# Slot counts of the value projection in the software-pipelined attention phase, under a fixed TensorE order

A Trainium2 kernel in Tile, reviewed for correctness before it was run.

## The reference

~~~python
import numpy as np
import jax
import jax.numpy as jnp
def _softmax(x, axis=-1):
    return jax.nn.softmax(x, axis=axis)
def _gelu(x):
    return jax.nn.gelu(x, approximate=True)
def _silu(x):
    return jax.nn.silu(x)
def _sigmoid(x):
    return jax.nn.sigmoid(x)
def _layernorm(x, axis=-1, eps=1e-05):
    m = jnp.mean(x, axis=axis, keepdims=True)
    v = jnp.var(x, axis=axis, keepdims=True)
    return (x - m) / jnp.sqrt(v + eps)
def _scatter_add(tgt, idx, src, axis=0):
    return tgt.at[idx].add(src)
def _segment_sum(src, seg, n):
    return jax.ops.segment_sum(src, seg, n)
kernel_name = 'mk_macaron_d2_jaxref_r8_bc55f7'
def setup_inputs(seed: int=0):
    np.random.seed(seed)
    _w = jnp.asarray
    def _L0_attn_setup():
        import jax, jax.numpy as jnp
        import numpy as np
        DIM = 128
        HEADS = 16
        DIM_HEAD = 64
        INNER = HEADS * DIM_HEAD
        EPS = 1e-10
        def safe_softmax(s):
            m = jnp.max(s, axis=-1, keepdims=True)
            e = jnp.exp(s - m)
            return e / (jnp.sum(e, axis=-1, keepdims=True) + EPS)
        key = jax.random.key(seed)
        ks = jax.random.split(key, 6)
        B, N = (4, 256)
        x = jax.random.normal(ks[0], (B, N, DIM), dtype=jnp.float32)
        s_in = 1.0 / np.sqrt(DIM)
        s_inner = 1.0 / np.sqrt(INNER)
        Wq = jax.random.uniform(ks[1], (INNER, DIM), jnp.float32, -s_in, s_in)
        Wk = jax.random.uniform(ks[2], (INNER, DIM), jnp.float32, -s_in, s_in)
        Wv = jax.random.uniform(ks[3], (INNER, DIM), jnp.float32, -s_in, s_in)
        Wo = jax.random.uniform(ks[4], (DIM, INNER), jnp.float32, -s_inner, s_inner)
        bo = jax.random.uniform(ks[5], (DIM,), jnp.float32, -s_inner, s_inner)
        return {'x': x, 'Wq': Wq, 'Wk': Wk, 'Wv': Wv, 'Wo': Wo, 'bo': bo}
    _L0_attn_in = _L0_attn_setup()
    def _L0_ffn_setup():
        import jax, jax.numpy as jnp
        import numpy as np
        BLOCK = 16
        _GRID = jnp.array([0.0, 0.5, 1.0, 1.5, 2.0, 3.0, 4.0, 6.0], dtype=jnp.float32)
        _MID = jnp.array([0.25, 0.75, 1.25, 1.75, 2.5, 3.5, 5.0], dtype=jnp.float32)
        def fp4_quant_dequant(x):
            shape = x.shape
            xb = x.reshape(shape[:-1] + (shape[-1] // BLOCK, BLOCK))
            scale = jnp.max(jnp.abs(xb), axis=-1, keepdims=True) / 6.0
            scale = jnp.maximum(scale, jnp.float32(1e-12))
            xn = xb / scale
            idx = jnp.searchsorted(_MID, jnp.abs(xn))
            q = _GRID[idx] * jnp.sign(xn) * scale
            return q.reshape(shape)
        def fp4_linear(x, w):
            xq = fp4_quant_dequant(x)
            wq = fp4_quant_dequant(w)
            return jnp.einsum('bsk,nk->bsn', xq, wq)
        key = jax.random.key(seed)
        k1, k2, k3, k4 = jax.random.split(key, 4)
        H, I = (128, 352)
        x = jax.random.normal(k1, (4, 512, H), dtype=jnp.float32)
        w_gate = jax.random.normal(k2, (I, H), dtype=jnp.float32) * 0.02
        w_up = jax.random.normal(k3, (I, H), dtype=jnp.float32) * 0.02
        w_down = jax.random.normal(k4, (H, I), dtype=jnp.float32) * 0.02
        return {'x': x, 'w_gate': w_gate, 'w_up': w_up, 'w_down': w_down}
    _L0_ffn_in = _L0_ffn_setup()
    def _L1_attn_setup():
        import jax, jax.numpy as jnp
        import numpy as np
        DIM = 128
        DEPTH = 6
        LN_EPS = 1e-05
        def _layernorm(x, gamma, beta):
            mu = jnp.mean(x, axis=-1, keepdims=True)
            var = jnp.mean(jnp.square(x - mu), axis=-1, keepdims=True)
            return (x - mu) * jax.lax.rsqrt(var + LN_EPS) * gamma + beta
        key = jax.random.key(seed)
        ks = jax.random.split(key, 6)
        b, n, d = (4, 256, DIM)
        x = jax.random.normal(ks[0], (b, n, d), dtype=jnp.float32)
        w_qkv = jax.random.normal(ks[1], (DEPTH, d, 3 * d), dtype=jnp.float32) * 0.02
        w_out = jax.random.normal(ks[2], (DEPTH, d, d), dtype=jnp.float32) * 0.02
        b_out = jnp.zeros((DEPTH, d), dtype=jnp.float32)
        gamma = jnp.ones((DEPTH, d), dtype=jnp.float32)
        beta = jnp.zeros((DEPTH, d), dtype=jnp.float32)
        return {'x': x, 'w_qkv': w_qkv, 'w_out': w_out, 'b_out': b_out, 'gamma': gamma, 'beta': beta}
    _L1_attn_in = _L1_attn_setup()
    def _L1_ffn_setup():
        import jax, jax.numpy as jnp
        import numpy as np
        B, S, D = (4, 128, 128)
        E, K = (8, 2)
        H = 2 * D
        key = jax.random.key(seed)
        ks = jax.random.split(key, 5)
        x = jax.random.normal(ks[0], (B, S, D), dtype=jnp.float32)
        Wg = jax.random.normal(ks[1], (E, D), dtype=jnp.float32) * 0.02
        W1 = jax.random.normal(ks[2], (E, H, D), dtype=jnp.float32) * 0.02
        W2 = jax.random.normal(ks[3], (E, H, D), dtype=jnp.float32) * 0.02
        W3 = jax.random.normal(ks[4], (E, D, H), dtype=jnp.float32) * 0.02
        return {'x': x, 'Wg': Wg, 'W1': W1, 'W2': W2, 'W3': W3}
    _L1_ffn_in = _L1_ffn_setup()
    _d = {'L0_attn_x': _L0_attn_in['x'], 'L0_attn_Wq': _L0_attn_in['Wq'], 'L0_attn_Wk': _L0_attn_in['Wk'], 'L0_attn_Wv': _L0_attn_in['Wv'], 'L0_attn_Wo': _L0_attn_in['Wo'], 'L0_attn_bo': _L0_attn_in['bo'], 'L0_ffn_w_gate': _L0_ffn_in['w_gate'], 'L0_ffn_w_up': _L0_ffn_in['w_up'], 'L0_ffn_w_down': _L0_ffn_in['w_down'], 'L1_attn_w_qkv': _L1_attn_in['w_qkv'], 'L1_attn_w_out': _L1_attn_in['w_out'], 'L1_attn_b_out': _L1_attn_in['b_out'], 'L1_attn_gamma': _L1_attn_in['gamma'], 'L1_attn_beta': _L1_attn_in['beta'], 'L1_ffn_Wg': _L1_ffn_in['Wg'], 'L1_ffn_W1': _L1_ffn_in['W1'], 'L1_ffn_W2': _L1_ffn_in['W2'], 'L1_ffn_W3': _L1_ffn_in['W3']}
    _x0 = _d['L0_attn_x']
    _d['L0_attn_x'] = jax.random.normal(jax.random.fold_in(jax.random.key(seed), 1), (8, 512, 128), dtype=_x0.dtype)
    del _x0
    return _d
def reference(L0_attn_x, L0_attn_Wq, L0_attn_Wk, L0_attn_Wv, L0_attn_Wo, L0_attn_bo, L0_ffn_w_gate, L0_ffn_w_up, L0_ffn_w_down, L1_attn_w_qkv, L1_attn_w_out, L1_attn_b_out, L1_attn_gamma, L1_attn_beta, L1_ffn_Wg, L1_ffn_W1, L1_ffn_W2, L1_ffn_W3):
    def _L0_attn_ref(x, Wq, Wk, Wv, Wo, bo):
        import jax, jax.numpy as jnp
        import numpy as np
        DIM = 128
        HEADS = 16
        DIM_HEAD = 64
        INNER = HEADS * DIM_HEAD
        EPS = 1e-10
        def safe_softmax(s):
            m = jnp.max(s, axis=-1, keepdims=True)
            e = jnp.exp(s - m)
            return e / (jnp.sum(e, axis=-1, keepdims=True) + EPS)
        B, N, _ = x.shape
        scale = DIM_HEAD ** (-0.5)
        def split_heads(t):
            return t.reshape(B, N, HEADS, DIM_HEAD).transpose(0, 2, 1, 3)
        q = split_heads(x @ Wq.T)
        k = split_heads(x @ Wk.T)
        v = split_heads(x @ Wv.T)
        sim = jnp.einsum('bhid,bhjd->bhij', q, k) * scale
        attn = safe_softmax(sim)
        out = jnp.einsum('bhij,bhjd->bhid', attn, v)
        out = out.transpose(0, 2, 1, 3).reshape(B, N, INNER)
        return out @ Wo.T + bo
    def _L0_ffn_ref(x, w_gate, w_up, w_down):
        import jax, jax.numpy as jnp
        import numpy as np
        BLOCK = 16
        _GRID = jnp.array([0.0, 0.5, 1.0, 1.5, 2.0, 3.0, 4.0, 6.0], dtype=jnp.float32)
        _MID = jnp.array([0.25, 0.75, 1.25, 1.75, 2.5, 3.5, 5.0], dtype=jnp.float32)
        def fp4_quant_dequant(x):
            shape = x.shape
            xb = x.reshape(shape[:-1] + (shape[-1] // BLOCK, BLOCK))
            scale = jnp.max(jnp.abs(xb), axis=-1, keepdims=True) / 6.0
            scale = jnp.maximum(scale, jnp.float32(1e-12))
            xn = xb / scale
            idx = jnp.searchsorted(_MID, jnp.abs(xn))
            q = _GRID[idx] * jnp.sign(xn) * scale
            return q.reshape(shape)
        def fp4_linear(x, w):
            xq = fp4_quant_dequant(x)
            wq = fp4_quant_dequant(w)
            return jnp.einsum('bsk,nk->bsn', xq, wq)
        gate = fp4_linear(x, w_gate)
        y = fp4_linear(x, w_up)
        h = jax.nn.silu(gate) * y
        return fp4_linear(h, w_down)
    def _L1_attn_ref(x, w_qkv, w_out, b_out, gamma, beta):
        import jax, jax.numpy as jnp
        import numpy as np
        DIM = 128
        DEPTH = 6
        LN_EPS = 1e-05
        def _layernorm(x, gamma, beta):
            mu = jnp.mean(x, axis=-1, keepdims=True)
            var = jnp.mean(jnp.square(x - mu), axis=-1, keepdims=True)
            return (x - mu) * jax.lax.rsqrt(var + LN_EPS) * gamma + beta
        depth = w_qkv.shape[0]
        for l in range(depth):
            residual = x
            h = _layernorm(x, gamma[l], beta[l])
            qkv = h @ w_qkv[l]
            q, k, v = jnp.split(qkv, 3, axis=-1)
            q = jax.nn.softmax(q, axis=1)
            k = jax.nn.softmax(k, axis=2)
            context = jnp.einsum('bic,bjc->bij', k, v)
            out = jnp.einsum('bic,bij->bjc', q, context)
            out = out @ w_out[l] + b_out[l]
            x = out + residual
        return x
    def _L1_ffn_ref(x, Wg, W1, W2, W3):
        import jax, jax.numpy as jnp
        import numpy as np
        B, S, D = (4, 128, 128)
        E, K = (8, 2)
        H = 2 * D
        gate_out = jnp.einsum('bsd,ed->bse', x, Wg)
        top_v, top_i = jax.lax.top_k(gate_out, K)
        probs = jax.nn.softmax(top_v, axis=-1)
        out = jnp.zeros_like(x)
        for e in range(E):
            w_e = jnp.sum(probs * (top_i == e), axis=-1)
            h1 = jnp.einsum('bsd,hd->bsh', x, W1[e])
            h2 = jnp.einsum('bsd,hd->bsh', x, W2[e])
            g = h1 * jax.nn.sigmoid(h1) * h2
            y = jnp.einsum('bsh,dh->bsd', g, W3[e])
            out = out + y * w_e[..., None]
        return out
    x = L0_attn_x
    x = x + 0.5 * _L0_ffn_ref(_layernorm(x, axis=-1), L0_ffn_w_gate, L0_ffn_w_up, L0_ffn_w_down)
    x = x + _L0_attn_ref(_layernorm(x, axis=-1), L0_attn_Wq, L0_attn_Wk, L0_attn_Wv, L0_attn_Wo, L0_attn_bo)
    x = x + 0.5 * _L0_ffn_ref(_layernorm(x, axis=-1), L0_ffn_w_gate, L0_ffn_w_up, L0_ffn_w_down)
    x = x + 0.5 * _L1_ffn_ref(_layernorm(x, axis=-1), L1_ffn_Wg, L1_ffn_W1, L1_ffn_W2, L1_ffn_W3)
    x = x + _L1_attn_ref(_layernorm(x, axis=-1), L1_attn_w_qkv, L1_attn_w_out, L1_attn_b_out, L1_attn_gamma, L1_attn_beta)
    x = x + 0.5 * _L1_ffn_ref(_layernorm(x, axis=-1), L1_ffn_Wg, L1_ffn_W1, L1_ffn_W2, L1_ffn_W3)
    return x
_drawn_inputs = setup_inputs
def setup_inputs(seed=0):
    import zlib
    import numpy as np
    out = dict(_drawn_inputs(seed))
    spreads = {'L1_attn_b_out': (0.0, 0.1), 'L1_attn_gamma': (1.0, 0.6), 'L1_attn_beta': (0.0, 0.8)}
    factors = {'L0_attn_Wq': 5.1,
     'L0_attn_Wk': 5.061,
     'L0_attn_Wv': 3.155,
     'L0_attn_Wo': 3.175,
     'L0_attn_bo': 2.81,
     'L0_ffn_w_gate': 5.691,
     'L0_ffn_w_up': 5.532,
     'L0_ffn_w_down': 5.553,
     'L1_attn_w_qkv': 8.0,
     'L1_attn_w_out': 8.0,
     'L1_ffn_Wg': 8.0,
     'L1_ffn_W1': 8.0,
     'L1_ffn_W2': 8.0,
     'L1_ffn_W3': 8.0}
    for name, (base, spread) in spreads.items():
        noise = np.random.default_rng([zlib.crc32(name.encode()), seed]).standard_normal(out[name].shape)
        drawn = base * np.exp(spread * noise) if base else spread * noise
        out[name] = jnp.asarray(drawn.astype(out[name].dtype))
    for name, factor in factors.items():
        out[name] = (out[name] * factor).astype(out[name].dtype)
    return out
~~~

## The kernel before

This version deadlocked:

~~~text
DeadlockException: Deadlock detected!
Tile xh_4870 (needed by I-4871, InstTensorScalarPtr from kernel.py::125) is waiting for a slot of tag 'xh' (without tag= or offset=, a tile's tag is its name) of pool 'norm' (bufs=3); all of that tag's slots are held by xh_1832, xh_2832, xh_3832.
Tile v_1324 (needed by I-1325, InstTensorCopy from kernel.py::278) is waiting for a slot of tag 'v' (without tag= or offset=, a tile's tag is its name) of pool 'a_sb' (bufs=2); all of that tag's slots are held by v_1159, v_1222.
Tile pr_1343 (needed by I-1344, InstMatmult from kernel.py::132) is waiting for a slot of tag 'misc' of pool 'misc' (bufs=1); all of that tag's slots are held by pv_1319.
Tile wide_1460 (needed by I-1461, InstTensorCopy from kernel.py::329) is waiting for a slot of tag 'wide' (without tag= or offset=, a tile's tag is its name) of pool 'a_sb' (bufs=1); all of that tag's slots are held by wide_1341.
If the tiles on a line above must be live at the same time, raise bufs= for their tag or give some of them another tag.
  line 625, in kernel: with tile.TileContext(nc) as tc:
~~~

~~~python
from contextlib import ExitStack
import concourse.bass as bass
from concourse import mybir
from concourse._compat import with_exitstack
from concourse.masks import make_identity
F32 = mybir.dt.float32
I32 = mybir.dt.int32
AF = mybir.ActivationFunctionType
ALU = mybir.AluOpType
AX = mybir.AxisListType
PSUM = bass.MemoryType.PSUM
P = 128
D = 128
NB = 8
TT = 512
NC = TT // P
GT = 4
HEADS, DH = 16, 64
NPAIR = HEADS // 2
FI = 352
FK = [(0, 128), (128, 128), (256, 96)]
BLOCK = 16
E = 8
HID = 256
DEPTH = 6
EPS = 1e-5
EXP_BITS = 0x7F800000
MAGIC = 1.5 * 2.0**22
TOWARD_ZERO = 1.0 - 2.0**-23
@with_exitstack
def macaron_kernel(
    ctx: ExitStack,
    tc,
    x_in: bass.AP,
    wqT: bass.AP,
    wkT: bass.AP,
    wvT: bass.AP,
    woT: bass.AP,
    bo: bass.AP,
    w_gate: bass.AP,
    w_up: bass.AP,
    w_down: bass.AP,
    w_qkv: bass.AP,
    w_vT: bass.AP,
    w_out: bass.AP,
    b_out: bass.AP,
    gammaT: bass.AP,
    betaT: bass.AP,
    wgT: bass.AP,
    w1T: bass.AP,
    w2T: bass.AP,
    w3T: bass.AP,
    out: bass.AP,
):
    nc = tc.nc
    const = ctx.enter_context(tc.tile_pool(name="const", bufs=1))
    stat = ctx.enter_context(tc.tile_pool(name="stat", bufs=2))
    norm = ctx.enter_context(tc.tile_pool(name="norm", bufs=3))
    route = ctx.enter_context(tc.tile_pool(name="route", bufs=2))
    misc = ctx.enter_context(tc.tile_pool(name="misc", bufs=1, space=PSUM))
    ident = const.tile([P, P], F32, name="ident")
    make_identity(nc, ident)
    eps = const.tile([P, 1], F32, name="eps")
    nc.vector.memset(eps, EPS)
    idx8 = const.tile([P, E], F32, name="idx8")
    for e in range(E):
        nc.vector.memset(idx8[:, e : e + 1], float(e - E))
    xs = []
    for t in range(NB):
        xt = const.tile([P, NC, D], F32, name=f"x{t}", tag=f"x{t}")
        xs.append(xt)
    def load_x(t):
        nc.sync.dma_start(xs[t], x_in[t].rearrange("(c p) d -> p c d", p=P))
    load_x(0)
    NW = 3 * P + 3 * P + FI
    wraw = const.tile([P, NW], F32, name="wraw")
    nc.vector.memset(wraw[:, 2 * P : 3 * P], 0.0)
    nc.vector.memset(wraw[:, 5 * P : 6 * P], 0.0)
    for i, w in enumerate((w_gate, w_up)):
        for r, (k0, kn) in enumerate(FK):
            col = (3 * i + r) * P
            nc.scalar.dma_start(wraw[:kn, col : col + P], w[k0 : k0 + kn, :])
    nc.scalar.dma_start(wraw[:, 6 * P :], w_down)
    for t in range(1, NB):
        load_x(t)
    def load(name, shape, src, engine):
        w = const.tile(shape, F32, name=name, tag=name)
        engine.dma_start(w, src)
        return w
    wq_sb = load("wq_sb", [P, HEADS * DH], wqT, nc.sync)
    wk_sb = load("wk_sb", [P, HEADS * DH], wkT, nc.sync)
    wv_sb = load("wv_sb", [P, HEADS * DH], wvT, nc.sync)
    wo_sb = load("wo_sb", [P, NPAIR, D], woT.rearrange("(k p) m -> p k m", p=P), nc.sync)
    bo_sb = load("bo_sb", [P, D], bo.partition_broadcast(P), nc.sync)
    wg_sb = load("wg_sb", [P, E], wgT, nc.sync)
    w1_sb = load("w1_sb", [P, E, HID], w1T, nc.sync)
    w2_sb = load("w2_sb", [P, E, HID], w2T, nc.sync)
    w3_sb = load(
        "w3_sb", [P, E, HID // P, D], w3T.rearrange("e (k p) d -> p e k d", p=P), nc.sync
    )
    wqkv_sb = load("wqkv_sb", [P, DEPTH, 2 * D], w_qkv[:, :, : 2 * D].rearrange("l d c -> d l c"), nc.sync)
    wvT_sb = load("wvT_sb", [P, DEPTH, D], w_vT.rearrange("l d c -> d l c"), nc.sync)
    wout_sb = load("wout_sb", [P, DEPTH, D], w_out.rearrange("l d c -> d l c"), nc.sync)
    bout_sb = load("bout_sb", [P, DEPTH, D], b_out.partition_broadcast(P), nc.sync)
    gamma_sb = load("gamma_sb", [P, DEPTH], gammaT, nc.sync)
    beta_sb = load("beta_sb", [P, DEPTH], betaT, nc.sync)
    def ln_stats(tiles):
        n = len(tiles) * NC
        st = stat.tile([P, n, 6], F32, name="st", tag="st")
        mv = stat.tile([P, n, 2], F32, name="mv", tag="mv", bufs=3)
        for i, xt in enumerate(tiles):
            for c in range(NC):
                nc.vector.bn_stats(st[:, i * NC + c, :], xt[:, c, :])
        for i in range(n):
            nc.vector.bn_aggr(mv[:, i, :], st[:, i, :])
        sd = stat.tile([P, n], F32, name="sd", tag="sd")
        nc.scalar.activation(sd, mv[:, :, 1], AF.Sqrt, bias=eps)
        rstd = stat.tile([P, n], F32, name="rstd", tag="rstd", bufs=3)
        nc.vector.reciprocal(rstd, sd)
        return mv, rstd
    def ln_apply(dst, xt, stats, i):
        mv, rstd = stats
        for c in range(NC):
            k = i * NC + c
            nc.vector.tensor_scalar(
                dst[:, c, :], xt[:, c, :], mv[:, k, 0:1], rstd[:, k : k + 1],
                ALU.subtract, ALU.mult,
            )
    def transpose4(src, name):
        ps = misc.tile([P, TT], F32, name=name, tag="misc")
        for c in range(NC):
            nc.tensor.transpose(ps[:, c * P : (c + 1) * P], src[:, c, :], ident)
        return ps
    def ln_transposed(dst, xt, stats, i):
        xh = norm.tile([P, NC, D], F32, name="xh", tag="xh")
        ln_apply(xh, xt, stats, i)
        ps = transpose4(xh, "xhT")
        nc.scalar.copy(dst, ps)
    def quantize(pool, src, tag, n):
        nb = n // BLOCK
        bc = [P, nb, BLOCK]
        def blocks(t):
            return t.rearrange("p (n k) -> p n k", k=BLOCK)
        sc = pool.tile([P, nb], F32, name=f"{tag}_sc", tag=f"{tag}_sc")
        nc.vector.tensor_reduce(sc, blocks(src), AX.X, ALU.max, apply_absolute_value=True)
        nc.vector.tensor_scalar(sc, sc, 1.0 / 6.0, 1e-12, ALU.mult, ALU.max)
        rs = pool.tile([P, nb], F32, name=f"{tag}_rs", tag=f"{tag}_rs")
        nc.vector.reciprocal(rs, sc)
        xn = pool.tile([P, n], F32, name=f"{tag}_xn", tag=f"{tag}_xn")
        nc.vector.tensor_tensor(blocks(xn), blocks(src), rs[:, :, None].to_broadcast(bc), ALU.mult)
        mg = pool.tile([P, n], F32, name=f"{tag}_mg", tag=f"{tag}_mg")
        nc.vector.tensor_scalar(
            mg.bitcast(I32), xn.bitcast(I32), EXP_BITS, None, ALU.bitwise_and
        )
        nc.vector.tensor_scalar(mg, mg, 1.0, MAGIC, ALU.max, ALU.mult)
        nc.vector.scalar_tensor_tensor(xn, xn, TOWARD_ZERO, mg, ALU.mult, ALU.add)
        nc.vector.tensor_tensor(xn, xn, mg, ALU.subtract)
        xq = pool.tile([P, n], F32, name=f"{tag}_xq", tag=f"{tag}_xq")
        nc.gpsimd.tensor_tensor(blocks(xq), blocks(xn), sc[:, :, None].to_broadcast(bc), ALU.mult)
        return xq
    wgu = const.tile([P, 2, FI], F32, name="wgu")
    wdn = const.tile([P, 3, D], F32, name="wdn")
    with tc.tile_pool(name="wq4", bufs=1) as wpool:
        wq4 = quantize(wpool, wraw, "w4", NW)
        for i in range(2):
            ps = misc.tile([P, TT], F32, name="wT", tag="misc")
            for r, (k0, kn) in enumerate(FK):
                col = (3 * i + r) * P
                nc.tensor.transpose(
                    ps[:, k0 : k0 + kn], wq4[:kn, col : col + P], ident[:kn, :kn]
                )
            nc.scalar.copy(wgu[:, i, :], ps[:, :FI])
        ps = misc.tile([P, TT], F32, name="wdT", tag="misc")
        for r, (k0, kn) in enumerate(FK):
            nc.tensor.transpose(
                ps[:kn, r * D : (r + 1) * D], wq4[:, 6 * P + k0 : 6 * P + k0 + kn], ident
            )
        nc.scalar.copy(wdn[:, 0:2, :].rearrange("p r d -> p (r d)"), ps[:, : 2 * D])
        nc.scalar.copy(wdn[:96, 2, :], ps[:96, 2 * D : 3 * D])
    def ffn4(ph):
        with tc.tile_pool(name=f"f{ph}_sb", bufs=2) as sb, tc.tile_pool(
            name=f"f{ph}_gu", bufs=2, space=PSUM
        ) as ps_gu, tc.tile_pool(name=f"f{ph}_t", bufs=3, space=PSUM) as ps_t:
            stats = {}
            def hidden(t):
                if t % GT == 0:
                    stats[t // GT] = ln_stats(xs[t : t + GT])
                xh = norm.tile([P, NC, D], F32, name="xh", tag="xh")
                ln_apply(xh, xs[t], stats[t // GT], t % GT)
                xq = quantize(sb, xh.rearrange("p c d -> p (c d)"), "x4", NC * D)
                pst = ps_t.tile([P, TT], F32, name="xqT_ps", tag="t")
                for c in range(NC):
                    nc.tensor.transpose(
                        pst[:, c * P : (c + 1) * P], xq[:, c * D : (c + 1) * D], ident
                    )
                xqT = sb.tile([P, TT], F32, name="xqT", tag="xqT")
                nc.scalar.copy(xqT, pst)
                h = sb.tile([P, NC, FI], F32, name="h", tag="h")
                for c in range(NC):
                    pg = ps_gu.tile([P, FI], F32, name="pg", tag="pg")
                    pu = ps_gu.tile([P, FI], F32, name="pu", tag="pu")
                    lhsT = xqT[:, c * P : (c + 1) * P]
                    nc.tensor.matmul(pg, lhsT, wgu[:, 0, :], start=True, stop=True)
                    nc.tensor.matmul(pu, lhsT, wgu[:, 1, :], start=True, stop=True)
                    sg = sb.tile([P, FI], F32, name="sg", tag="sg")
                    nc.scalar.activation(sg, pg, AF.Silu)
                    nc.vector.tensor_tensor(h[:, c, :], sg, pu, ALU.mult)
                return h
            def down(t, h):
                hq = quantize(sb, h.rearrange("p c f -> p (c f)"), "h4", NC * FI)
                hqT = sb.tile([P, 3, TT], F32, name="hqT", tag="hqT")
                for r, (k0, kn) in enumerate(FK):
                    pst = ps_t.tile([P, TT], F32, name="hqT_ps", tag="t")
                    for c in range(NC):
                        nc.tensor.transpose(
                            pst[:kn, c * P : (c + 1) * P],
                            hq[:, c * FI + k0 : c * FI + k0 + kn],
                            ident,
                        )
                    nc.scalar.copy(hqT[:kn, r, :], pst[:kn, :])
                py = ps_t.tile([P, NC, D], F32, name="py", tag="t")
                for c in range(NC):
                    for r, (k0, kn) in enumerate(FK):
                        nc.tensor.matmul(
                            py[:, c, :],
                            hqT[:kn, r, c * P : (c + 1) * P],
                            wdn[:kn, r, :],
                            start=(r == 0),
                            stop=(r == 2),
                        )
                nc.vector.scalar_tensor_tensor(xs[t], py, 0.5, xs[t], ALU.mult, ALU.add)
            h = hidden(0)
            for t in range(NB):
                ahead = hidden(t + 1) if t + 1 < NB else None
                down(t, h)
                h = ahead
    def attention():
        scale = DH**-0.5
        with tc.tile_pool(name="a_sb", bufs=2) as sb, tc.tile_pool(
            name="a_sc", bufs=2, space=PSUM
        ) as ps_s, tc.tile_pool(name="a_pt", bufs=2, space=PSUM) as ps_p, tc.tile_pool(
            name="a_o", bufs=1, space=PSUM
        ) as ps_o:
            stats, hTs, oTs = {}, {}, {}
            qTs, kTs, vs, pos, sums, rs = {}, {}, {}, {}, {}, {}
            probs, probsT = {}, {}
            NPT = NB * NPAIR
            def prepare(b):
                if b % GT == 0:
                    stats[b // GT] = ln_stats(xs[b : b + GT])
                hTs[b] = sb.tile([P, TT], F32, name="hT", tag="hT")
                ln_transposed(hTs[b], xs[b], stats[b // GT], b % GT)
                nc.gpsimd.tensor_tensor(
                    xs[b], xs[b], bo_sb[:, None, :].to_broadcast([P, NC, D]), ALU.add
                )
                oTs[b] = sb.tile([P, NPAIR, TT], F32, name="oT", tag="oT")
            def cols(g):
                return slice(g % NPAIR * P, (g % NPAIR + 1) * P)
            def project_q(g):
                ps = misc.tile([P, TT], F32, name="pq", tag="misc")
                nc.tensor.matmul(ps, wq_sb[:, cols(g)], hTs[g // NPAIR], start=True, stop=True)
                qTs[g] = sb.tile([P, TT], F32, name="qT", tag="qT")
                nc.scalar.mul(qTs[g], ps, scale)
            def project_k(g):
                ps = misc.tile([P, TT], F32, name="pk", tag="misc")
                nc.tensor.matmul(ps, wk_sb[:, cols(g)], hTs[g // NPAIR], start=True, stop=True)
                kTs[g] = sb.tile([P, TT], F32, name="kT", tag="kT")
                nc.scalar.copy(kTs[g], ps)
            def project_v(g):
                ps = misc.tile([P, NC, P], F32, name="pv", tag="misc")
                hT = hTs[g // NPAIR]
                for c in range(NC):
                    nc.tensor.matmul(
                        ps[:, c, :], hT[:, c * P : (c + 1) * P], wv_sb[:, cols(g)],
                        start=True, stop=True,
                    )
                vs[g] = sb.tile([P, NC, P], F32, name="v", tag="v")
                nc.scalar.copy(vs[g], ps)
            def scores(g, c):
                if c == 0:
                    sums[g] = sb.tile([P, NC * 2], F32, name="sums", tag="sums")
                ps = ps_s.tile([P, 2, TT], F32, name="pS", tag="pS")
                for j in range(2):
                    rows = slice(j * DH, (j + 1) * DH)
                    nc.tensor.matmul(
                        ps[:, j, :], qTs[g][rows, c * P : (c + 1) * P], kTs[g][rows, :],
                        start=True, stop=True,
                    )
                probs[g, c] = ps
            def softmax(g, c):
                ps = probs[g, c]
                nmax = sb.tile([P, 2], F32, name="nmax", tag="nmax", bufs=4)
                nc.vector.tensor_reduce(nmax, ps, AX.X, ALU.max, negate=True)
                pe = sb.tile([P, 2, TT], F32, name="pe", tag="pe", bufs=3)
                for j in range(2):
                    nc.scalar.activation(
                        pe[:, j, :], ps[:, j, :], AF.Exp, bias=nmax[:, j : j + 1],
                        accum_out=sums[g][:, 2 * c + j : 2 * c + j + 1],
                    )
                probs[g, c] = pe
            def transposes(g, c):
                if c == 0:
                    probsT[g] = sb.tile([P, 2, NC, TT], F32, name="aT", tag="aT")
                pe = probs.pop((g, c))
                for j in range(2):
                    ps = ps_p.tile([P, NC, P], F32, name="pT", tag="pT")
                    for k in range(NC):
                        nc.tensor.transpose(ps[:, k, :], pe[:, j, k * P : (k + 1) * P], ident)
                    dst = probsT[g][:, j, :, c * P : (c + 1) * P]
                    if j == 1 and c == 3:
                        nc.scalar.copy(dst, ps)
                    else:
                        nc.vector.tensor_copy(dst, ps)
            def times_v(g, ks):
                if ks[0] == 0:
                    pos[g] = ps_o.tile([P, TT], F32, name="po", tag="po")
                for k in ks:
                    for j in range(2):
                        rows = slice(j * DH, (j + 1) * DH)
                        nc.tensor.matmul(
                            pos[g][rows, :], vs[g][:, k, rows], probsT[g][:, j, k, :],
                            start=(k == 0), stop=(k == NC - 1),
                        )
            def spread(g):
                rsum = sb.tile([P, NC * 2], F32, name="rsum", tag="rsum")
                nc.vector.tensor_scalar(rsum, sums.pop(g), 1e-10, None, ALU.add)
                nc.vector.reciprocal(rsum, rsum)
                wide = sb.tile([P, NC, P], F32, name="wide", tag="wide", bufs=1)
                nc.gpsimd.tensor_copy(
                    wide.rearrange("p c (j d) -> p (c j) d", d=DH),
                    rsum[:, :, None].to_broadcast([P, NC * 2, DH]),
                )
                ps = transpose4(wide, "pr")
                rs[g] = sb.tile([P, TT], F32, name="r", tag="r", bufs=1)
                nc.scalar.copy(rs[g], ps)
            def finish(g):
                b, pr = divmod(g, NPAIR)
                del probsT[g]
                nc.vector.tensor_tensor(oTs[b][:, pr, :], pos.pop(g), rs.pop(g), ALU.mult)
            def project_out(b):
                py = misc.tile([P, NC, D], F32, name="py", tag="misc")
                for c in range(NC):
                    for k in range(NPAIR):
                        nc.tensor.matmul(
                            py[:, c, :], oTs[b][:, k, c * P : (c + 1) * P], wo_sb[:, k, :],
                            start=(k == 0), stop=(k == NPAIR - 1),
                        )
                nc.vector.tensor_tensor(xs[b], py, xs[b], ALU.add)
            prepare(0)
            project_q(0)
            project_k(0)
            project_v(0)
            pe_order = ExitStack()
            pe_order.enter_context(tc.manual_schedule(engines={mybir.EngineType.PE}))
            for g in range(NPT + 1):
                new, old, nxt = g < NPT, g > 0, g + 1 < NPT
                if new:
                    scores(g, 0)
                    scores(g, 1)
                    softmax(g, 0)
                    softmax(g, 1)
                if old:
                    transposes(g - 1, 2)
                if nxt:
                    project_q(g + 1)
                if old:
                    transposes(g - 1, 3)
                if nxt:
                    project_k(g + 1)
                if old:
                    times_v(g - 1, (0, 1))
                if new:
                    scores(g, 2)
                    scores(g, 3)
                    softmax(g, 2)
                    softmax(g, 3)
                    transposes(g, 0)
                if nxt:
                    project_v(g + 1)
                if new:
                    transposes(g, 1)
                if old:
                    spread(g - 1)
                    times_v(g - 1, (2, 3))
                    finish(g - 1)
                    if g % NPAIR == 0:
                        project_out(g // NPAIR - 1)
                if g % NPAIR == NPAIR - 3 and g // NPAIR + 1 < NB:
                    prepare(g // NPAIR + 1)
            pe_order.close()
    def first_max(G, n, m, oh):
        bc = [P, n, E]
        idx = idx8[:, None, :].to_broadcast(bc)
        nc.vector.tensor_reduce(m, G, AX.X, ALU.max)
        nc.vector.tensor_tensor(oh, G, m[:, :, None].to_broadcast(bc), ALU.is_equal)
        nc.vector.tensor_tensor(oh, oh, idx, ALU.mult)
        first = route.tile([P, n], F32, name="first", tag="first")
        nc.vector.tensor_reduce(first, oh, AX.X, ALU.min)
        nc.vector.tensor_tensor(oh, idx, first[:, :, None].to_broadcast(bc), ALU.is_equal)
    def moe_route(tiles):
        n = len(tiles) * NC
        bc = [P, n, E]
        stats = ln_stats(tiles)
        hT = route.tile([P, len(tiles), TT], F32, name="mhT", tag="mhT")
        for i, xt in enumerate(tiles):
            ln_transposed(hT[:, i, :], xt, stats, i)
        pg = misc.tile([P, n, E], F32, name="pgate", tag="misc")
        for k in range(n):
            i, c = divmod(k, NC)
            nc.tensor.matmul(
                pg[:, k, :], hT[:, i, c * P : (c + 1) * P], wg_sb, start=True, stop=True
            )
        G = route.tile(bc, F32, name="G", tag="G")
        nc.vector.tensor_copy(G, pg)
        m1 = route.tile([P, n], F32, name="m1", tag="m1")
        m2 = route.tile([P, n], F32, name="m2", tag="m2")
        oh1 = route.tile(bc, F32, name="oh1", tag="oh1")
        oh2 = route.tile(bc, F32, name="oh2", tag="oh2")
        first_max(G, n, m1, oh1)
        nc.vector.scalar_tensor_tensor(G, oh1, -3.0e38, G, ALU.mult, ALU.add)
        first_max(G, n, m2, oh2)
        nc.vector.tensor_tensor(m2, m2, m1, ALU.subtract)
        nc.scalar.activation(m2, m2, AF.Exp)
        nc.vector.tensor_scalar(m1, m2, 1.0, None, ALU.add)
        nc.vector.reciprocal(m1, m1)
        nc.vector.tensor_scalar(m1, m1, 0.5, None, ALU.mult)
        nc.vector.tensor_tensor(m2, m2, m1, ALU.mult)
        w = route.tile(bc, F32, name="wexp", tag="wexp")
        nc.vector.tensor_tensor(w, oh1, m1[:, :, None].to_broadcast(bc), ALU.mult)
        nc.vector.tensor_tensor(oh2, oh2, m2[:, :, None].to_broadcast(bc), ALU.mult)
        nc.vector.tensor_tensor(w, w, oh2, ALU.add)
        return hT, w
    def moe(ph, last):
        NH = HID // P
        with tc.tile_pool(name=f"m{ph}_sb", bufs=3) as sb, tc.tile_pool(
            name=f"m{ph}_h", bufs=2, space=PSUM
        ) as ps_h, tc.tile_pool(name=f"m{ph}_y", bufs=2, space=PSUM) as ps_y:
            def hidden(rhs, e):
                gT = sb.tile([P, NH, TT], F32, name="gT", tag="gT")
                for k in range(NH):
                    cols = slice(k * P, (k + 1) * P)
                    p1 = ps_h.tile([P, TT], F32, name="p1", tag="p1")
                    nc.tensor.matmul(p1, w1_sb[:, e, cols], rhs, start=True, stop=True)
                    p2 = ps_h.tile([P, TT], F32, name="p2", tag="p2")
                    nc.tensor.matmul(p2, w2_sb[:, e, cols], rhs, start=True, stop=True)
                    s = sb.tile([P, TT], F32, name="s", tag="s")
                    nc.scalar.activation(s, p1, AF.Silu)
                    nc.vector.tensor_tensor(gT[:, k, :], s, p2, ALU.mult)
                return gT
            def combine(t, e, gT, w):
                xt = xs[t]
                py = ps_y.tile([P, NC, D], F32, name="pym", tag="pym")
                for c in range(NC):
                    for k in range(NH):
                        nc.tensor.matmul(
                            py[:, c, :], gT[:, k, c * P : (c + 1) * P], w3_sb[:, e, k, :],
                            start=(k == 0), stop=(k == NH - 1),
                        )
                for c in range(NC):
                    kc = (t % GT) * NC + c
                    nc.vector.scalar_tensor_tensor(
                        xt[:, c, :], py[:, c, :], w[:, kc, e : e + 1], xt[:, c, :],
                        ALU.mult, ALU.add,
                    )
                if last and e == E - 1:
                    nc.sync.dma_start(out[t].rearrange("(c p) d -> p c d", p=P), xt)
            behind = None
            for t in range(NB):
                if t % GT == 0:
                    hT, w = moe_route(xs[t : t + GT])
                for e in range(E):
                    hidden_done = hidden(hT[:, t % GT, :], e)
                    if behind is not None:
                        combine(*behind)
                    behind = (t, e, hidden_done, w)
            combine(*behind)
    def linear_attention():
        with tc.tile_pool(name="l_y", bufs=1) as ypool, tc.tile_pool(
            name="l_sb", bufs=6
        ) as sb, tc.tile_pool(name="l_big", bufs=5, space=PSUM) as ps_b, tc.tile_pool(
            name="l_small", bufs=2, space=PSUM
        ) as ps_m:
            def layer(l, batches, ys):
                wq_l = wqkv_sb[:, l, 0:D]
                wk_l = wqkv_sb[:, l, D : 2 * D]
                stats = ln_stats([ys[b] for b in batches])
                hTs, eqs, rqs, eks, rks, ms = [], [], [], [], [], []
                for i, b in enumerate(batches):
                    y = ys[b]
                    xh = norm.tile([P, NC, D], F32, name="xh", tag="xh")
                    ln_apply(xh, y, stats, i)
                    ph = ps_b.tile([P, TT], F32, name="ph", tag="big")
                    for c in range(NC):
                        nc.tensor.transpose(ph[:, c * P : (c + 1) * P], xh[:, c, :], ident)
                    hT = sb.tile([P, TT], F32, name="lhT", tag="hT")
                    nc.scalar.activation(
                        hT, ph, AF.Identity,
                        scale=gamma_sb[:, l : l + 1], bias=beta_sb[:, l : l + 1],
                    )
                    hTs.append(hT)
                    nc.gpsimd.tensor_tensor(
                        y, y, bout_sb[:, l, None, :].to_broadcast([P, NC, D]), ALU.add
                    )
                for hT in hTs:
                    pq = ps_b.tile([P, TT], F32, name="lpq", tag="big")
                    nc.tensor.matmul(pq, wq_l, hT, start=True, stop=True)
                    nmq = sb.tile([P, 1], F32, name="nmq", tag="nmq")
                    nc.vector.tensor_reduce(nmq, pq, AX.X, ALU.max, negate=True)
                    eq = sb.tile([P, TT], F32, name="eq", tag="eq")
                    sq = sb.tile([P, 1], F32, name="sq", tag="sq")
                    nc.scalar.activation(eq, pq, AF.Exp, bias=nmq, accum_out=sq)
                    rq = sb.tile([P, 1], F32, name="rq", tag="rq")
                    nc.vector.reciprocal(rq, sq)
                    eqs.append(eq)
                    rqs.append(rq)
                    pk = ps_b.tile([P, NC, D], F32, name="lpk", tag="big")
                    for c in range(NC):
                        nc.tensor.matmul(
                            pk[:, c, :], hT[:, c * P : (c + 1) * P], wk_l, start=True, stop=True
                        )
                    nmk = sb.tile([P, NC], F32, name="nmk", tag="nmk")
                    nc.vector.tensor_reduce(nmk, pk, AX.X, ALU.max, negate=True)
                    ek = sb.tile([P, NC, D], F32, name="ek", tag="ek")
                    sk = sb.tile([P, NC], F32, name="sk", tag="sk")
                    for c in range(NC):
                        nc.scalar.activation(
                            ek[:, c, :], pk[:, c, :], AF.Exp, bias=nmk[:, c : c + 1],
                            accum_out=sk[:, c : c + 1],
                        )
                    rk = sb.tile([P, NC], F32, name="rk", tag="rk")
                    nc.vector.reciprocal(rk, sk)
                    eks.append(ek)
                    rks.append(rk)
                for i in range(len(batches)):
                    pqt = ps_b.tile([P, NC, D], F32, name="pqt", tag="big")
                    for c in range(NC):
                        nc.tensor.transpose(pqt[:, c, :], eqs[i][:, c * P : (c + 1) * P], ident)
                    eqt = sb.tile([P, NC, D], F32, name="eqt", tag="eqt")
                    nc.vector.tensor_tensor(
                        eqt, pqt, rks[i][:, :, None].to_broadcast([P, NC, D]), ALU.mult
                    )
                    eqs[i] = eqt
                for i in range(len(batches)):
                    pm = ps_m.tile([P, D], F32, name="pm", tag="small")
                    for c in range(NC):
                        nc.tensor.matmul(
                            pm, eqs[i][:, c, :], eks[i][:, c, :], start=(c == 0), stop=(c == NC - 1)
                        )
                    mT = sb.tile([P, D], F32, name="mT", tag="mT")
                    nc.vector.tensor_scalar(mT, pm, rqs[i], None, ALU.mult)
                    ms.append(mT)
                for i in range(len(batches)):
                    pm = ps_m.tile([P, D], F32, name="pm2", tag="small")
                    nc.tensor.matmul(pm, ms[i], wout_sb[:, l, :], start=True, stop=True)
                    ms[i] = sb.tile([P, D], F32, name="lm2", tag="m2")
                    nc.scalar.copy(ms[i], pm)
                for i in range(len(batches)):
                    pm = ps_m.tile([P, D], F32, name="pm3", tag="small")
                    nc.tensor.matmul(pm, wvT_sb[:, l, :], ms[i], start=True, stop=True)
                    ms[i] = sb.tile([P, D], F32, name="lm3", tag="m3")
                    nc.scalar.copy(ms[i], pm)
                for i, b in enumerate(batches):
                    po = ps_b.tile([P, NC, D], F32, name="lpo", tag="big")
                    for c in range(NC):
                        nc.tensor.matmul(
                            po[:, c, :], hTs[i][:, c * P : (c + 1) * P], ms[i], start=True, stop=True
                        )
                    nc.vector.tensor_tensor(ys[b], po, ys[b], ALU.add)
                    if l == DEPTH - 1:
                        nc.gpsimd.tensor_tensor(xs[b], xs[b], ys[b], ALU.add)
            ys = []
            for b in range(NB):
                if b % GT == 0:
                    stats = ln_stats(xs[b : b + GT])
                y = ypool.tile([P, NC, D], F32, name=f"y{b}", tag=f"y{b}")
                ln_apply(y, xs[b], stats, b % GT)
                ys.append(y)
            for l in range(DEPTH):
                for g in range(NB // GT):
                    layer(l, list(range(g * GT, (g + 1) * GT)), ys)
    ffn4(0)
    attention()
    ffn4(1)
    moe(0, last=False)
    linear_attention()
    moe(1, last=True)
def _layouts(inputs):
    import numpy as np
    a = {k: np.asarray(v) for k, v in inputs.items()}
    return {
        "x": a["L0_attn_x"],
        "wqT": a["L0_attn_Wq"].T,
        "wkT": a["L0_attn_Wk"].T,
        "wvT": a["L0_attn_Wv"].T,
        "woT": a["L0_attn_Wo"].T,
        "bo": a["L0_attn_bo"],
        "w_gate": a["L0_ffn_w_gate"],
        "w_up": a["L0_ffn_w_up"],
        "w_down": a["L0_ffn_w_down"],
        "w_qkv": a["L1_attn_w_qkv"],
        "w_vT": a["L1_attn_w_qkv"][:, :, 2 * D :].transpose(0, 2, 1),
        "w_out": a["L1_attn_w_out"],
        "b_out": a["L1_attn_b_out"],
        "gammaT": a["L1_attn_gamma"].T,
        "betaT": a["L1_attn_beta"].T,
        "wgT": a["L1_ffn_Wg"].T,
        "w1T": a["L1_ffn_W1"].transpose(2, 0, 1),
        "w2T": a["L1_ffn_W2"].transpose(2, 0, 1),
        "w3T": a["L1_ffn_W3"].transpose(0, 2, 1),
    }
def kernel(**inputs):
    import numpy as np
    import concourse.bacc as bacc
    import concourse.tile as tile
    from concourse.bass_utils import run_bass_kernel_spmd
    nc = bacc.Bacc("TRN2", target_bir_lowering=False, num_devices=1)
    arrays, args = {}, []
    for name, v in _layouts(inputs).items():
        v = np.ascontiguousarray(v)
        arrays[f"in_{name}"] = v
        args.append(
            nc.dram_tensor(f"in_{name}", v.shape, mybir.dt.from_np(v.dtype), kind="ExternalInput").ap()
        )
    args.append(nc.dram_tensor("out_0", (NB, TT, D), F32, kind="ExternalOutput").ap())
    with tile.TileContext(nc) as tc:
        macaron_kernel(tc, *args)
    r = run_bass_kernel_spmd(nc, [arrays], core_ids=[0])
    return r.results[0]["out_0"]
~~~

## The change

The attention phase pipelines head pairs: while pair g runs its scores and softmax, pair g-1 finishes its value product and pair g+1 is projected, with TensorE held to program order. The change gives the projected values of a pair a third slot, so that the values of pairs g-1, g and g+1 can be live together. `project_v(g + 1)` can then leave its PSUM bank before pair g-1 has finished with its own values, and the shared `misc` bank is free for the softmax-normaliser transposes.

~~~diff
--- before.py
+++ after.py
@@ -273,9 +273,9 @@
                     nc.tensor.matmul(
                         ps[:, c, :], hT[:, c * P : (c + 1) * P], wv_sb[:, cols(g)],
                         start=True, stop=True,
                     )
-                vs[g] = sb.tile([P, NC, P], F32, name="v", tag="v")
+                vs[g] = sb.tile([P, NC, P], F32, name="v", tag="v", bufs=3)
                 nc.scalar.copy(vs[g], ps)
             def scores(g, c):
                 if c == 0:
                     sums[g] = sb.tile([P, NC * 2], F32, name="sums", tag="sums")
~~~

## The check

The check is the build for the chip, then a run in the instruction-level simulator with its race detector on. The run must end, and the outputs must be finite and agree with the reference within bounds. The ways it can end:

A. it passes
B. a data race: two accesses to the same memory (SBUF, PSUM or DRAM) that nothing orders, a PSUM bank conflict among them
C. a semaphore race: a wait that different increments can meet, or an increment or clear that is not ordered with a wait and can change what the wait sees
D. deadlock or hang: instructions wait on each other for ever, whether the build finds the cycle, the simulator stops, or the run times out
E. NaN or inf turns up in an output or on the way
F. wrong values: finite, but they differ from the reference by more than the check allows
G. a read of memory that was never written or still holds another tile's data, or an access out of bounds
H. the build refuses the kernel: no space, an operand or instruction that the hardware rules do not allow, or a check of the builder such as low-precision accumulation
I. the chip stops the program with an error

## The review, before the run

**The reported cycle.** In trip g, TensorE order is S(g,0), S(g,1), T(g-1,2), Q(g+1), T(g-1,3), K(g+1), V(g-1;0,1), S(g,2), S(g,3), T(g,0), PV(g+1), T(g,1), R(g-1), V(g-1;2,3). R is the `spread` transposes.
- With two `v` slots, `nc.scalar.copy(vs[g], ps)` for v[g+1] waited for v[g-1].
- v[g-1] is read until V(g-1;2,3), which TensorE issues after R(g-1).
- R(g-1) writes `tag="misc"` (bufs=1), still held by the unevacuated `pv`. That closed the loop at g=1 with v0 and v1 held.
- With `bufs=3`, v[g-1], v[g] and v[g+1] fit. v[g-2] was released by V(g-2;2,3) in trip g-1. The edge is gone.
- The `xh` and `wide` waits in the message are run-ahead work behind this block. They are not separate cycles.

**Other slots under the fixed order.**
- `misc` (1) runs pq, pk, pv, pr, py, xhT. qT and kT (2 each) need pair g-1's copies, last read by S(g-1,3). r (1) needs `finish(g-2)`. hT (2) needs batch b-1's, last read at trip 8b-2. All precede their waiters.
- `pe` (3): pe(g,0) takes the slot freed by T(g-1,1). pe(g,1) waits for T(g-1,2), pe(g,2) for T(g-1,3) and pe(g,3) for T(g,0). Each of those transposes precedes the scores that depend on the wait. S(g+1,1) needs exp(g,3), which needs only T(g,0).
- `pS` (2): S(g,2) needs exp(g,0) and S(g,3) needs exp(g,1). Both are satisfiable.
- `aT` (2): aT[g] needs V(g-2;2,3), in trip g-1. `po` (1) needs `finish(g-2)`. `wide` (1) needs R(g-2). `sums` and `rsum` (2) are safe.
- `oT` gets a slot at its first write, in `finish`. Batch b-2 has already passed `project_out`.
- The last trip, g=64, runs only the `old` half and `project_out(7)`. `prepare` stops at g=53.

**SBUF space, the place deserving least trust.** These are bytes per partition, with small tiles rounded to 32.
- const 82720, stat 1472, norm 6144, route 20864: 111200 in all.
- a_sb: hT 4096, oT 32768, qT and kT 8192, v 6144, pe 12288, aT 32768, wide and r 4096, small tiles 256: 100608 in all.
- The total is 211808. The Trainium skill's SBUF page gives about 208 KiB usable, or 212992. About 1.1 KiB remains. It fits, but coarser padding of the small tiles could use that up.
- The ffn, moe and linear-attention pools are smaller.

**PSUM.** Attention uses 1+4+2+1 = 8 banks, linear attention 1+5+2 = 8, ffn 1+4+3 = 8 and moe 7. In `times_v` two accumulation groups share the `po` bank on partitions 0–63 and 64–127. The skill's PSUM page makes the start-flag clearing per bank and 32-partition quadrant, so neither group disturbs the other.

**Ordering and races.** Every access goes through pool tiles, so Tile emits the waits. There are no manual semaphores. `xs[b]` receives `bo` only after `ln_apply` reads it, and the statistics of a four-batch group precede its first modification.

**Layouts and reads.**
- `wide` index 2c+j matches the `sums` columns, and all eight are written. `probsT` indexing matches `vs[g][:, k, rows]`. `woT` packs (k p).
- The 96-row FFN remainder is zeroed in `wraw` and sliced by `kn` everywhere else. No unwritten read was found.
- Linear attention's reassociation h·Wv·M·Wout is algebraically right.

**Numerics.** The magic constant gives steps of 0.5, 1 and 2 by binade. `TOWARD_ZERO` sends ties downward, as `searchsorted` does. Reciprocal in place of division can flip a rare FP4 rounding or a near-tied expert. The change touches no arithmetic.

**Later phases.** Slots of one tag go in code order, and no cross-tag loop was found in `layer`, `moe` or `ffn4`. The scheduler had not reached these phases before, so some doubt stays.

Chances: A 78, B 2, C 1, D 6, E 1, F 4, G 1, H 6, I 1.
Forecast: A

## The result

The version passed the check. It also gave the right result on a Trainium2 chip.

## Why

**What decides it.** Two builds differ in one token: `tag="v"` against `tag="v", bufs=3`. The first deadlocked with four waits, and the second passed. So the missing `v` slot was necessary to the deadlock. The waits on `xh`, `misc` and `wide` needed no change of their own.

**The old loop, in code order.** Before the loop, `project_v(0)` takes the first `v` slot, and trip 0's `project_v(1)` takes the second. Trip 1 runs `project_v(2)`, then `spread(0)`, then `times_v(0, (2, 3))`. Trip 1 could not be passed, so `v_1324` is v[2], and its holders `v_1159` and `v_1222` are v[0] and v[1].

- `pv_1319` comes first. Only `nc.scalar.copy(vs[g], ps)` evacuates it, and that copy is the first write of `v_1324`.
- `pr_1343`, the transposes of `spread(0)`, comes next. It waits for the single `misc` bank held by `pv_1319`.
- The last read of v[0], `times_v(g - 1, (2, 3))`, comes after that. `manual_schedule` keeps TensorE in this order, so it cannot pass the blocked transposes.

The copy therefore waited for v[0], v[0] for the product, the product for the `pr` transposes, and these for the copy.

**The new order.** With three slots, v[g+1] takes the slot of v[g-2]. That tile's last read is `times_v(g-2, (2, 3))` in trip g-1, ahead of `project_v(g + 1)` on TensorE. The copy runs, `misc` is freed, and `pr` gets its bank. Three is the exact need, because v[g-1], v[g] and v[g+1] are live together at that point.

**The `hT` slots.** `prepare(b)` runs at the end of trip 8b-3, while hT[b-1] is read until `project_v` in trip 8b-2. Two slots let hT[b] take the place of hT[b-2], last read in trip 8b-10. With one slot, the copy out of `xhT` would wait for projections that need the `misc` bank `xhT` holds, the same shape of loop (not run).

**The `pe` and `pS` slots.** pe(g,3) takes the slot of pe(g,0), which `transposes(g, 0)` frees. That call stands after `scores(g, 3)` but before the next trip's `scores(g+1, 1)`, which needs the `pS` slot (two banks) that exp(g,3) frees. Moving both `transposes(g, 0)` and `transposes(g, 1)` behind the next trip's second scores would close a loop (not run).

**The `po` bank.** The two heads accumulate in `pos[g][rows, :]` on partitions 0–63 and 64–127. Both groups are open together over all four `k`, each with `start=(k == 0)`. The simulator follows the written-bits, and the outputs agreed.

**Space.** The extra slot costs 2048 bytes per partition. By the review's count the attention phase then uses 211808 of about 208 KiB, leaving about 1 KiB. A fourth slot would not fit by that count (not run). The pass shows that the pools fit, but no tool printed the margin.

**Not settled.** Whether two slots would do with `spread(g - 1)` moved ahead of `project_v(g + 1)`, or without the fixed TensorE order, is not run.

## On a chip

The chip run gave the right result, so nothing is left open for that run. One place where a simulator could have flattered is the `po` bank with two open accumulation groups: the PSUM page of the Trainium skill says a start flag clears written-bits per bank and 32-partition quadrant, and that a mistake there gives wrong numbers with no error. The separation rests on that page and on the `rows` slices in `times_v`.

## The review in hindsight

The forecast was right. The deciding step was "With `bufs=3`, v[g-1], v[g] and v[g+1] fit. v[g-2] was released by V(g-2;2,3) in trip g-1." It followed from writing out TensorE's order for one trip and finding the last read of each slot's previous holder. Reading the `xh` and `wide` lines as run-ahead work was also borne out, since both went away without a change of their own.

One line is right but leaves its index unsaid: "hT (2) needs batch b-1's, last read at trip 8b-2. All precede their waiters." Read like the pair index g just before it, b is the batch in progress. The waiter is then `prepare(b + 1)` in trip 8b+5, which takes the slot of hT[b-1], and trip 8b-2 comes before it. The section Why counts from the batch being prepared, so there the same tile is hT[b-2], last read in trip 8b-10. Putting the condition `g % NPAIR == NPAIR - 3` beside the last `project_v` of a batch shows this.

## What to carry to other kernels

When an engine is held to program order, write out its order for one trip. For each tag with n slots, find the last read that frees a slot for the new tile (here that of the tile n places earlier) and check that it does not stand behind work that waits for the new tile's first write. A tile that fills a shared PSUM bank is held until its last reader has run, so where that reader is a copy, the copy's own destination slot belongs in the same count. When a deadlock report lists several waits, look for the one whose removal frees the rest. Here one more slot on `v` cleared all four.
